# A change to a kernel

A Trainium2 kernel in Tile. Each change is traced through the code before it is run; then its result is given, and at the end why.

## The inputs

From the reference program:

~~~python
kernel_name = 'mk_gnn_preln_d1_gnn_r8_ca77dd'
_drawn_inputs = setup_inputs
def setup_inputs(seed: int=0):
    np.random.seed(seed)
    _w = jnp.asarray
    def _rec_inputs():
        import jax
        import jax.numpy as jnp
        _gk = jax.random.key(seed)
        x = -0.000202 + 1 * jax.random.normal(jax.random.fold_in(_gk, 1), (6250, 128), jnp.float32)
        src = jax.random.randint(jax.random.fold_in(_gk, 2), (200000,), 0, 6250, jnp.int32)
        dst = jnp.minimum((6250 * jax.random.uniform(jax.random.fold_in(_gk, 3), (200000,)) ** 2.0).astype(jnp.int32), 49999)
        _o = jnp.argsort(dst, stable=True)
        src = src[_o]
        dst = dst[_o]
        edge_attr_20 = jax.random.uniform(jax.random.fold_in(_gk, 11), (200000, 20), jnp.float32, 0.0, 1)
        edge_weight1 = jax.random.uniform(jax.random.fold_in(_gk, 13), (200000, 1), jnp.float32, 0.0, 1)
        return (x, src, dst, edge_attr_20, edge_weight1)
    x, src, dst, edge_attr_20, edge_weight1 = _rec_inputs()
    def _L0_gnn_setup():
        import jax, jax.numpy as jnp
        import numpy as np
        N_ATOMS = 6250
        N_PAIRS = 200000
        F = 128
        NF = 128
        RBF = 20
        LOG2 = float(np.log(2.0))
        def shifted_softplus(x):
            return jax.nn.softplus(x) - LOG2
        key = jax.random.key(seed)
        ks = jax.random.split(key, 12)
        inv = lambda n: 1.0 / np.sqrt(n)
        return {'atomic_embedding': jax.random.normal(ks[0], (N_ATOMS, F), jnp.float32), 'pair_indices': jax.random.randint(ks[1], (2, N_PAIRS), 0, N_ATOMS, jnp.int32), 'f_ij': jax.random.uniform(ks[2], (N_PAIRS, RBF), jnp.float32), 'f_ij_cutoff': jax.random.uniform(ks[3], (N_PAIRS, 1), jnp.float32), 'W_in': jax.random.normal(ks[4], (F, NF), jnp.float32) * inv(F), 'W_f1': jax.random.normal(ks[5], (RBF, NF), jnp.float32) * inv(RBF), 'b_f1': jnp.zeros((NF,), jnp.float32), 'W_f2': jax.random.normal(ks[6], (NF, NF), jnp.float32) * inv(NF), 'b_f2': jnp.zeros((NF,), jnp.float32), 'W_o1': jax.random.normal(ks[7], (NF, F), jnp.float32) * inv(NF), 'b_o1': jnp.zeros((F,), jnp.float32), 'W_o2': jax.random.normal(ks[8], (F, F), jnp.float32) * inv(F), 'b_o2': jnp.zeros((F,), jnp.float32)}
    _L0_gnn_all = _L0_gnn_setup()
    _L0_gnn_in = {k: v for k, v in _L0_gnn_all.items() if k in ('W_in', 'W_f1', 'b_f1', 'W_f2', 'b_f2', 'W_o1', 'b_o1', 'W_o2', 'b_o2')}
    del _L0_gnn_all
    return {'x': x, 'src': src, 'dst': dst, 'edge_attr_20': edge_attr_20, 'edge_weight1': edge_weight1, 'L0_gnn_W_in': _L0_gnn_in['W_in'], 'L0_gnn_W_f1': _L0_gnn_in['W_f1'], 'L0_gnn_b_f1': _L0_gnn_in['b_f1'], 'L0_gnn_W_f2': _L0_gnn_in['W_f2'], 'L0_gnn_b_f2': _L0_gnn_in['b_f2'], 'L0_gnn_W_o1': _L0_gnn_in['W_o1'], 'L0_gnn_b_o1': _L0_gnn_in['b_o1'], 'L0_gnn_W_o2': _L0_gnn_in['W_o2'], 'L0_gnn_b_o2': _L0_gnn_in['b_o2']}
def setup_inputs(seed=0):
    import zlib
    import numpy as np
    out = dict(_drawn_inputs(seed))
    spreads = {'L0_gnn_b_f1': (0.0, 0.1),
     'L0_gnn_b_f2': (0.0, 0.1),
     'L0_gnn_b_o1': (0.0, 0.1),
     'L0_gnn_b_o2': (0.0, 0.1)}
    factors = {}
    for name, (base, spread) in spreads.items():
        noise = np.random.default_rng([zlib.crc32(name.encode()), seed]).standard_normal(out[name].shape)
        drawn = base * np.exp(spread * noise) if base else spread * noise
        out[name] = jnp.asarray(drawn.astype(out[name].dtype))
    for name, factor in factors.items():
        out[name] = (out[name] * factor).astype(out[name].dtype)
    return out
~~~

## The kernel

This version passes the check below. Parts that the changes do not touch are left out, as marked.

~~~python
from contextlib import ExitStack
import concourse.bass as bass
import concourse.tile as tile
# ... lines 4 to 9 stand in the diff
F16 = mybir.dt.float16
AF = mybir.ActivationFunctionType
ALU = mybir.AluOpType
AX = mybir.AxisListType
PSUM = bass.MemoryType.PSUM
DRAM = bass.MemoryType.DRAM
SP = mybir.EngineType.SP
EPS = 1e-5
P = 128
SC = 1024
SEG = 512
GRP = 16
CAP = 32
OVC = 64
SLOTS = GRP * CAP + OVC
MP0 = 8
MPGAPS = (2, 2, 2, 3)
MPEND = 0
RND = 8
EXTRA = 0
RKQ = 8
UOFF = (2, 6)
SW = 16
LEARLY = 8
LLATE = 16
LCAP = 7
PW = 387
MW = 388
PREP_GAP = 9
TAIL_AHEAD = 5
WIN = 21
WSEG = 256
HB = 64
NR = 3 * WIN
NACC = 4
FPARTS = ((0, 3), (3, 2), (5, 1))
CQ = 16
EARLY_N = 256
ZMAX = 60.0
@with_exitstack
def tile_gnn(ctx: ExitStack, tc: tile.TileContext, x, fB, cT, srcT, srcr, dstr, win_, wf1, wf2, bias, bo1c, wo1,
             wo2, consts, ident, cmap, out, n_edges):
    nc = tc.nc
    N = out.shape[0]
    NP = x.shape[0]
    NB, RB, BE = fB.shape
    EP = NB * BE
    KF = 6 * RB
    K1 = KF + 3
    FE = RB * BE // P
    NSC = EP // SC
    HALF = NSC // 2
    spread = big(NSC)
    NCH = -(-n_edges // P)
    NQ = -(-NCH // 4)
    NPT = NP // P
    groups = node_groups(NP)
    tgroups = [(g * 512, min(4, (NP - g * 512) // P)) for g in range(-(-NP // 512))]
    NG = len(groups)
    caps = base_caps(NP, NSC)
    ACC_R = NP + P
    GN = NP // GRP
    ZR = 10 if ACC_R % 10 == 0 else 1
    ZL = 3
    K1_END, K2_END, K3_END = 2, 8, 140
    Z2, Z3 = [0,0,1,1,2,2,3,3,4,4], [5+2*j for j in range(10)]
    mpq = sorted_quads(NQ)
    mpi = {q: n for n, q in enumerate(mpq)}
    units = unit_its(mpq)
    splain = [q for q in range(NQ) if q not in mpi]
    plain = {q: n for n, q in enumerate(splain)}
    NS = len(splain)
    LB, LE = listed(NS) if spread else (0, 0)
    CE = min(128, EP // P) if spread else EP // P
    CB = min(4 * NS + 64, EP // P) if spread else 0
    lend = splain[LE - 1] if LE else 0
    scat = [0] * (NQ + 60)
    for q in splain:
        scat[q + (2 if LB <= plain[q] < LE else 4)] += min(4, NCH - 4 * q)
    NW = (LE - LB) // SW
# ... lines 90 to 97 left out
    cp = ctx.enter_context(tc.tile_pool(name="cp", bufs=1))
# ... lines 99 to 102 left out
    sp_ = edge.enter_context(tc.tile_pool(name="sp", bufs=4))
    ps = edge.enter_context(tc.tile_pool(name="ps", bufs=2, space=PSUM))
    accs = []
    for k in range(NACC):
        a_ = dp.tile([ACC_R + LR, P], F32, name=f"acc{k}")
        accs.append(a_)
# ... lines 109 to 129 left out
    wo1_sb = cp.tile([P, P], F32, name="wo1_sb")
# ... lines 131 to 143 left out
    for i in range(2):
        mo_ = cp.tile([P, 132], F32, name=f"mo{i}")
        mos.append(mo_)
# ... lines 147 to 166 left out
    def prep_stat(g):
# ... lines 168 to 175 left out
        nc.vector.tensor_scalar(var[:, :T], mv[:, :T, 1], EPS, None, op0=ALU.add)
# ... lines 177 to 183 left out
    def prep_norm(g):
# ... lines 185 to 189 left out
        nc.vector.tensor_scalar(rs[:, :T], rs[:, :T], -0.5, 1.5, op0=ALU.mult, op1=ALU.add)
        nc.vector.tensor_tensor(rs[:, :T], rs[:, :T], r0[:, :T], op=ALU.mult)
        xn = wk.tile([P, 2, P], F32, tag="rm", name="xn", bufs=1)
        for t in range(T):
            nc.vector.tensor_scalar(xn[:, t], x_sb[:, o // P + t], pst[g]["mv"][:, t, 0:1], rs[:, t:t + 1],
                                    op0=ALU.subtract, op1=ALU.mult)
# ... lines 196 to 213 left out
    def prep_x1(g):
        T = groups[g][1]
        x3 = wk.tile([P, 2, 3, P], BF16, tag="x3", name="x3", bufs=1)
        nc.scalar.copy(x3[:, :T, 0], pst[g]["xs"][:, :T])
        pst[g]["x3"] = x3
    def prep_rm(g):
        T = groups[g][1]
        rm = wk.tile([P, 2, P], F32, tag="rm", name="rm", bufs=1)
        nc.vector.tensor_tensor(rm[:, :T], pst[g]["xs"][:, :T], pst[g]["x3"][:, :T, 0], op=ALU.subtract)
        pst[g]["rm"] = rm
    def prep_x2(g):
        T = groups[g][1]
        nc.scalar.copy(pst[g]["x3"][:, :T, 1], pst[g]["rm"][:, :T])
    def prep_x3(g):
# ... lines 228 to 230 left out
        nc.vector.tensor_tensor(x3[:, :T, 2], pst[g]["rm"][:, :T], x3[:, :T, 1], op=ALU.subtract)
# ... lines 232 to 241 left out
    def fb_1(b):
        f3 = wk.tile([P, 3, FE], BF16, tag="f3", name="f3", bufs=2)
        nc.scalar.copy(f3[:, 0], fst[b]["f"])
        fst[b]["f3"] = f3
    def fb_2(b):
        nc.vector.tensor_reduce(fmax[:, b:b + 1], fst[b]["f"], axis=AX.X, op=ALU.max, apply_absolute_value=True)
        fr = wk.tile([P, FE], F32, tag="fr", name="fr", bufs=1)
        nc.vector.tensor_tensor(fr, fst[b]["f"], fst[b]["f3"][:, 0], op=ALU.subtract)
        fst[b]["fr"] = fr
    def fb_3(b):
        nc.scalar.copy(fst[b]["f3"][:, 1], fst[b]["fr"])
    def fb_4(b):
        f3 = fst[b]["f3"]
        nc.vector.tensor_tensor(f3[:, 2], fst[b]["fr"], f3[:, 1], op=ALU.subtract)
# ... lines 256 to 290 left out
    def s1_oh(q):
        if q % 2 == 0:
            rb = loads[q // 2][1]
            oh = wk.tile([P, 512], BF16, tag="oh", name="oh")
            v = slice(0, min(2, NQ - q) * HB)
            nc.vector.tensor_scalar(oh[v], rb[v], rowid[v], None, op0=ALU.is_equal)
            late["oh"] = oh
        st[q]["oh"] = late["oh"]
# ... lines 299 to 343 left out
    def l_scan(w):
        dup = lst["dup", w]
        j = sp_.tile([P, 4 * SW], F32, tag="lj", name="lj", bufs=1)
        nc.vector.tensor_tensor_scan(j, dup, dup, 0.0, op0=ALU.add, op1=ALU.max)
# ... lines 348 to 356 left out
    def l_index(w):
        n0 = 4 * (LB + SW * w)
        dup, j, pre = lst.pop(("dup", w)), lst.pop(("j", w)), lst.pop(("pre", w))[:, 0:1]
        row = sp_.tile([P, 4 * SW], F32, tag="lrow", name="lrow", bufs=1)
        nc.vector.tensor_scalar(row, j, pre, None, op0=ALU.add)
        oh = sp_.tile([P, P + LCAP + 1], BF16, tag="loh", name="loh", bufs=1)
        nc.vector.tensor_scalar(oh[:, :P + LCAP], iotl, pre, None, op0=ALU.is_equal)
        bad = sp_.tile([P, 4 * SW], F32, tag="lbad", name="lbad", bufs=1)
        nc.vector.tensor_scalar(bad, row, float(P), None, op0=ALU.is_gt)
        nc.vector.scalar_tensor_tensor(bad, j, float(LCAP), bad, op0=ALU.is_gt, op1=ALU.max)
        nc.vector.tensor_scalar(row, row, float(l_base(w) - 1), None, op0=ALU.add)
        nc.vector.scalar_tensor_tensor(j, row, trash, bad, op0=ALU.subtract, op1=ALU.mult)
        nc.vector.tensor_tensor(row, row, j, op=ALU.subtract)
        nc.vector.tensor_tensor(row, row, dup, op=ALU.mult)
# ... lines 371 to 373 left out
        lst["ji", w], lst["oh", w] = ji, oh
    def l_id(w):
# ... lines 376 to 382 left out
        two = sp_.tile([P, LCAP, 2], BF16, tag="ltwo", name="ltwo", bufs=1)
        nc.vector.tensor_copy(two[:, :, 0], own)
        nc.vector.tensor_tensor(two[:, :, 1], own, two[:, :, 0], op=ALU.subtract)
        lst["two", w] = two
    def l_place(w):
        t = ps.tile([P, 512], F32, tag="B", name="lid", bufs=4)
        oh, two = lst.pop(("oh", w)), lst.pop(("two", w))
        for k in range(LCAP):
            o = LCAP - 1 - k
            nc.tensor.matmul(t[:, 0:2], oh[:, o:o + P], two[:, k], start=(k == 0), stop=(k == LCAP - 1))
        lst["lid", w] = t
    def l_take(w):
        nc.vector.tensor_reduce(idl[:, w:w + 1], lst.pop(("lid", w))[:, 0:2], axis=AX.X, op=ALU.add)
# ... lines 396 to 417 left out
    def l_copy(j):
        s = sp_.tile([P, 132], F32, tag="os", name="os", bufs=4)
        nc.scalar.copy(s[:, :P + 1], mp["L", j].pop("sum")[:, :P + 1])
        mp["L", j]["os"] = s
    def l_ji(j):
        jd = sp_.tile([P, 2], F32, tag="ojd", name="ojd", bufs=3)
        nc.vector.tensor_scalar(jd[:, 0:1], idl[:, j:j + 1], trash, None, op0=ALU.subtract)
# ... lines 425 to 429 left out
    def s2_pe_x(q):
# ... lines 431 to 437 left out
        for c in range(4):
            nc.tensor.matmul(xg[:, c, :], st[q]["oh"][a:a + NR, c * P:(c + 1) * P], wn[a:a + NR, c // 2, :],
# ... lines 440 to 460 left out
    def s3_pe(q):
# ... lines 462 to 465 left out
        for h in range(2):
# ... lines 467 to 470 left out
            st[q]["p"].append(pp)
    def s3_copy(q, h):
# ... lines 473 to 476 left out
        nc.scalar.copy(st[q]["s"][:, 2 * h:2 * h + 2, :129], st[q]["p"][h][:, :, :129])
    def s3_idx(q):
# ... lines 479 to 483 left out
        if late.get("jg") != g:
# ... lines 485 to 487 left out
            nc.vector.tensor_scalar(late["jd"][:, :n16], srcT_sb[:, 16 * g:16 * g + n16], trash, None,
                                    op0=ALU.subtract)
# ... lines 490 to 510 left out
    def scatter(s, ji, rows=ACC_R):
        k = acc_of(sc_n[0])
        sc_n[0] += 1
        nc.gpsimd.indirect_dma_start(out=accs[k][:rows, :], out_offset=bass.IndirectOffsetOnAxis(ap=ji, axis=0), in_=s,
                                     in_offset=None, compute_op=ALU.add)
    rk = {}
    mp = {}
    def rank_group(r):
# ... lines 519 to 528 left out
        nc.vector.tensor_tensor(G[:, :nc4], ge[:, :nc4, :GRP], ge[:, :nc4, 1:], op=ALU.subtract)
        cnt = wk.tile([P, 4 * RKQ], F32, tag="cnt", name="cnt", bufs=1)
        nc.vector.tensor_reduce(cnt[:, :nc4], ge[:, :nc4, 1:GRP], axis=AX.X, op=ALU.add)
        loc = wk.tile([P, 4 * RKQ], F32, tag="loc", name="loc", bufs=1)
        nc.vector.scalar_tensor_tensor(loc[:, :nc4], cnt[:, :nc4], float(-GN), srcf, op0=ALU.mult, op1=ALU.add)
        ext = wk.tile([P, 4 * RKQ, 3], BF16, tag="ext", name="ext")
        nc.vector.memset(ext[:, :, 0], 0.0)
        nc.vector.tensor_scalar(ext[:, :nc4, 1], loc[:, :nc4], float(-(GN // 2)), None, op0=ALU.add)
# ... lines 537 to 550 left out
    def rank_own(r):
# ... lines 552 to 556 left out
        nc.vector.tensor_reduce(rank, pr, axis=AX.X, op=ALU.add)
# ... lines 558 to 564 left out
    def rank_slot(r):
# ... lines 566 to 569 left out
        nc.vector.scalar_tensor_tensor(a, rk[r]["cnt"], float(CAP), rk[r]["rank"], op0=ALU.mult, op1=ALU.add)
        t = wk.tile([P, 4 * RKQ], F32, tag="rt", name="rt", bufs=1)
        tn = t[:, :n]
        nc.vector.scalar_tensor_tensor(tn, po, float(GRP * CAP), a, op0=ALU.add, op1=ALU.subtract)
        nc.vector.tensor_tensor(tn, tn, ov, op=ALU.mult)
        nc.vector.tensor_tensor(a, a, tn, op=ALU.add)
        nc.vector.scalar_tensor_tensor(tn, po, float(OVC), ov, op0=ALU.is_ge, op1=ALU.mult)
        pos = wk.tile([P, 4 * RKQ], F32, tag="pos", name="pos")
        nc.vector.scalar_tensor_tensor(pos[:, :n], tn, 4096.0, a, op0=ALU.mult, op1=ALU.add)
# ... lines 579 to 590 left out
    def part_new(q):
        mp.setdefault(q, {})["pt"] = wk.tile([P, 4, PW], F32, tag="pt", name="pt")
        return mp[q]["pt"]
    def part_rem(q, k):
        pt = mp[q]["pt"]
        a = pt[:, :, (k - 1) * P:k * P]
        nc.vector.tensor_tensor(pt[:, :, k * P:(k + 1) * P], a, high(a), op=ALU.subtract)
        if k == 2:
            del st[q]
    def part_ext(q):
        r, j = divmod(mpi[q], RKQ)
        nc.scalar.copy(mp[q]["pt"][:, :, 3 * P:PW], rk[r]["ext"][:, 4 * j:4 * j + 4])
    def permute(q, s):
        t = ps.tile([P, 512], F32, tag="B", name="pq", bufs=4)
        for c in range(4):
            nc.tensor.matmul(t[:, :PW], mp[q]["pm"][:, c, s * P:(s + 1) * P], high(mp[q]["pt"][:, c:c + 1, :PW])[:, 0],
                             start=(c == 0), stop=(c == 3))
        mp[q]["q", s] = t
    def perm_out(q, s):
        mp[q]["ms", s] = wk.tile([P, MW], BF16, tag=f"ms{s}", name="mst", bufs=RND + max(EXTRA, 2 * s))
        nc.scalar.copy(mp[q]["ms", s][:, :PW], mp[q].pop(("q", s))[:, :PW])
    def over_pe(q):
# ... lines 613 to 615 left out
        for c in range(4):
            w = mp[q]["pm"][:, c, GRP * CAP:]
            pt = high(mp[q]["pt"][:, c:c + 1])[:, 0]
            nc.tensor.matmul(o[:, :P + 3], w, pt[:, 2 * P:PW], start=(c == 0), stop=False)
            nc.tensor.matmul(o[:, :P], w, pt[:, P:2 * P], start=False, stop=False)
            nc.tensor.matmul(o[:, :P], w, pt[:, :P], start=False, stop=(c == 3))
        mp[q]["po"] = t
    def over_out(q):
        h = mpi[q] % 2 * OVC
        mo = mos[mpi[q] // 2 % 2]
        nc.scalar.copy(mo[h:h + OVC, :P + 3], mp[q].pop("po")[h:h + OVC, :P + 3])
    def over_none(q):
        nc.vector.memset(mos[mpi[q] // 2 % 2][OVC:, :P + 3], 0.0)
    def over_idx(q):
        mo = mos[mpi[q] // 2 % 2]
        so = sp_.tile([P, 1], F32, tag="ovs", name="ovs", bufs=3)
        nc.vector.scalar_tensor_tensor(so, mo[:, P + 2:P + 3], float(GN), mo[:, P + 1:P + 2], op0=ALU.mult, op1=ALU.add)
# ... lines 633 to 646 left out
        nc.vector.tensor_scalar(eq, mp[q].pop("row")[:, :P], mp[q]["so"], None, op0=ALU.is_equal)
# ... lines 648 to 652 left out
    def over_copy(q):
        s = sp_.tile([P, 132], F32, tag="os", name="os", bufs=4)
        nc.scalar.copy(s[:, :P + 4], mp[q].pop("sum")[:, :P + 4])
# ... lines 656 to 665 left out
    def unit_oh(r, s, h):
        qs = round_quads(mpq, r)
        for q in qs[:len(qs) // 2] if h == 0 else qs[len(qs) // 2:]:
# ... lines 669 to 671 left out
            mp[q]["oh"] = so
    un = {}
    def unit_pe(r, s):
        ts = []
        for g in range(4):
            t = ps.tile([P, 512], F32, tag="B", name="un", bufs=4)
            ts.append(t)
        qs = round_quads(mpq, r)
        for q in qs:
            for k in range(3):
                for g in range(4):
                    v = slice(g * CAP, (g + 1) * CAP)
                    nc.tensor.matmul(ts[g][:, :GN], mp[q]["ms", s][v, k * P:(k + 1) * P], mp[q]["oh"][v],
                                     start=(q == qs[0] and k == 0), stop=(q == qs[-1] and k == 2))
        un[r, s] = ts
    def unit_evac(r, s):
        for g, t in enumerate(un.pop((r, s))):
# ... lines 689 to 692 left out
            else:
                nc.vector.tensor_tensor(v, t[:, :GN], v, op=ALU.add)
# ... lines 695 to 707 left out
    def load_idx(s, lo, hi, tag, **kw):
        dst_sb = wk.tile([HALF, hi - lo], I32, tag=tag, name="dst_sb", **kw)
        nc.sync.dma_start(dst_sb, dstr[s * HALF:(s + 1) * HALF, lo:hi])
        src_i = wk.tile([HALF, hi - lo], I32, tag=tag, name="src_i", **kw)
        nc.sync.dma_start(src_i, srcr[s * HALF:(s + 1) * HALF, lo:hi])
        idx[s, lo] = (dst_sb, src_i)
# ... lines 714 to 724 left out
    def src_cast(s, lo, hi, eng, tag, **kw):
        s16 = wk.tile([HALF, hi - lo], I16, tag=tag, name="s16", **kw)
        eng.tensor_copy(s16, idx[s, lo][1])
        nc.sync.dma_start(src16[s * HALF:(s + 1) * HALF, lo:hi], s16)
    with tc.manual_schedule():
# ... lines 730 to 734 left out
        for i in range(3):
            ft_ = cp.tile([P, SC], BF16, name=f"ft{i}")
            fts.append(ft_)
# ... lines 738 to 766 left out
        def split3(dst, src, rows, c0, tag):
# ... lines 768 to 770 left out
            nc.vector.tensor_tensor(r, src, p[:, 0], op=ALU.subtract)
            nc.vector.tensor_copy(p[:, 1], r)
            nc.vector.tensor_tensor(p[:, 2], r, p[:, 1], op=ALU.subtract)
            nc.vector.tensor_scalar(dst, p[:, 0], con[:rows, c0:c0 + 1], None, op0=ALU.mult)
            for k in range(1, 3):
                nc.vector.scalar_tensor_tensor(dst, p[:, k], con[:rows, c0 + k:c0 + k + 1], dst, op0=ALU.mult,
                                               op1=ALU.add)
        def rel(s, lo, hi, tag, **kw):
            dst_sb = idx[s, lo][0]
            k0, k1 = lo // WSEG, hi // WSEG
            b_ = base_i[:, s, k0:k1]
            nc.vector.tensor_scalar(b_, dst_sb[:, ::WSEG], con[:HALF, 5 + s:6 + s], 0.0, op0=ALU.min, op1=ALU.max)
            rel_f = wk.tile([HALF, hi - lo], F32, tag="f3", name="rel_f", bufs=2)
            nc.vector.tensor_tensor(
                rel_f.rearrange("p (h e) -> p h e", e=WSEG), dst_sb.rearrange("p (h e) -> p h e", e=WSEG),
                b_.unsqueeze(2).to_broadcast([HALF, k1 - k0, WSEG]), op=ALU.subtract)
            rel_b = wk.tile([HALF, hi - lo], BF16, tag=tag, name="rel_b", **kw)
            nc.vector.tensor_scalar(rel_b, rel_f, 255.0, None, op0=ALU.min)
            nc.sync.dma_start(reld[s * HALF:(s + 1) * HALF, lo:hi], rel_b)
# ... lines 790 to 803 left out
        rel0 = rel(0, 0, SC, "pt")
# ... lines 805 to 808 left out
        src_cast(0, 0, SC, nc.gpsimd, "pt")
# ... lines 810 to 821 left out
        for i in range(2):
            m_ = cp.tile([P, 4, 132], F32, name=f"m{i}")
            nc.vector.tensor_copy(m_[:, :, 128:129], wgt.unsqueeze(1).to_broadcast([P, 4, 1]))
            ms.append(m_)
# ... lines 826 to 829 left out
        nc.vector.tensor_scalar(iotl, iotw[:, GN // 2:GN // 2 + P + LCAP], float(LCAP - 1), None, op0=ALU.subtract)
# ... lines 831 to 836 left out
        def at(i, point, fn, *a):
            hooks.setdefault((i, point), []).append((fn, a))
# ... lines 839 to 849 left out
        def half_load(k):
            t_ = wk.tile([HALF, 2, SEG], I32, tag="pm", name="half")
            v = slice(k * SEG, (k + 1) * SEG)
# ... lines 853 to 855 left out
        def half_piece(k):
            lo, hi = k * SEG, (k + 1) * SEG
            r = rel(1, lo, hi, "x3", bufs=1)
            src_cast(1, lo, hi, nc.vector, "h", bufs=1)
# ... lines 860 to 896 left out
        def late_loads():
            nc.sync.dma_start(bo2b, bias[1:2, :].to_broadcast([P, P]))
            nc.sync.dma_start(bo1_sb, bo1c)
            nc.sync.dma_start(wo1_sb, wo1)
# ... lines 901 to 908 left out
        def late_add():
            nc.vector.tensor_tensor(bo2b, bo2b, late["bps"][:, 0], op=ALU.add)
# ... lines 911 to 943 left out
        def r0_add(g):
# ... lines 945 to 947 left out
            nc.vector.tensor_tensor(v, u, v, op=ALU.add)
        def x_bias(t):
            n = min(4, NPT - t)
            v = x_sb[:, t:t + n]
            nc.vector.tensor_tensor(v, v, bo2b.unsqueeze(1).to_broadcast([P, n, P]),
                                    op=ALU.add)
# ... lines 954 to 1132 left out
    flagi = cp.tile([1, 2], I32, name="flagi")
    nc.vector.tensor_scalar(flagi[:, 0:1], flag1, 0.0, float(NCH), op0=ALU.is_gt, op1=ALU.mult)
    nc.vector.tensor_copy(flagi[:, 1:2], zcol[0:1, 3:4])
    anew = nc.values_load(flagi[:, 1:2], min_val=0, max_val=1, skip_runtime_bounds_check_because="0 or 1")
    with tc.For_i(0, anew, 1):
        nc.vector.memset(accT, 0.0)
        for k in range(1, NACC):
            for j in range(ZR):
                zero_piece(nc.sync, k, j)
    trips = nc.values_load(flagi[:, 0:1], min_val=0, max_val=NCH,
                           skip_runtime_bounds_check_because="0 or the number of chunks")
    with tc.For_i(0, trips, 1) as ci:
        dcol = wk.tile([P, 1], I32, bufs=1, tag="dcol", name="dcol")
        nc.sync.dma_start(dcol, dstr.rearrange("s (e o) -> (s e) o", o=1)[bass.ds(ci * P, P), :])
        rcol = wk.tile([P, 1], BF16, bufs=1, tag="rcol", name="rcol")
        nc.sync.dma_start(rcol, reld.rearrange("s (e o) -> (s e) o", o=1)[bass.ds(ci * P, P), :])
        scol = wk.tile([P, 1], I32, bufs=1, tag="scol", name="scol")
        nc.sync.dma_start(scol, srcr.rearrange("s (e o) -> (s e) o", o=1)[bass.ds(ci * P, P), :])
        ccol = wk.tile([P, 1], F32, bufs=1, tag="ccol", name="ccol")
        nc.sync.dma_start(ccol, cT[:, bass.ds(ci, 1)])
        xcol = wk.tile([P, 1], BF16, bufs=1, tag="xcol", name="xcol")
        cm = wk.tile([1, 1], I32, bufs=1, tag="cm", name="cm")
        nc.sync.dma_start(cm, cmap[0:1, bass.ds(ci, 1)])
        _, (cr,) = nc.values_load_multi_w_load_instructions(
            cm, engines=[SP], min_val=0, max_val=EP // P - 1,
            skip_runtime_bounds_check_because="a column of the table")
        nc.sync.dma_start(xcol, dropd[:, bass.ds(cr, 1)])
        sb = wk.tile([P, P], I32, bufs=1, tag="oeq", name="fsb")
        nc.sync.dma_start(sb, srcr.rearrange("s e -> (s e)")[bass.ds(ci * P, P)].unsqueeze(0).to_broadcast([P, P]))
        ft = wk.tile([P, P], BF16, tag="oh", name="fft")
        nc.vector.memset(ft[96:P, :], 1.0)
        fsel = fsd.rearrange("b g (r e) -> b (g r) e", r=RB)
        for g, m in FPARTS:
            nc.sync.dma_start(ft[g * RB:(g + m) * RB, :], fsel[bass.ds(ci // (BE // P), 1), :m * RB,
                                                               bass.ds((ci % (BE // P)) * P, P)]
                              .rearrange("o m e -> (o m) e"))
        x3 = wk.tile([P, 3, P], BF16, tag="pt", name="fx3")
        nc.gpsimd.indirect_dma_start(out=x3.rearrange("p k f -> p (k f)"), out_offset=None,
                                     in_=tab.rearrange("(n k) f -> n (k f)", k=3),
                                     in_offset=bass.IndirectOffsetOnAxis(ap=dcol[:, 0:1], axis=0))
        ok = wk.tile([P, 4], F32, bufs=1, tag="ok", name="ok")
        nc.vector.tensor_scalar(ok[:, 0:1], rcol, float(WIN), None, op0=ALU.is_ge)
        nc.vector.tensor_scalar(ok[:, 1:2], rcol, 0.0, None, op0=ALU.is_lt)
        nc.vector.tensor_tensor(ok[:, 2:3], ok[:, 0:1], ok[:, 1:2], op=ALU.add)
        nc.vector.tensor_tensor(ok[:, 2:3], ok[:, 2:3], zcol[:, 3:4], op=ALU.max)
        nc.vector.scalar_tensor_tensor(ok[:, 3:4], ok[:, 2:3], xcol, ccol, op0=ALU.max, op1=ALU.mult)
        xw = wk.tile([P, P], F32, bufs=1, tag="rm", name="fxw")
        nc.vector.tensor_tensor(xw, x3[:, 0], x3[:, 1], op=ALU.add)
        nc.vector.tensor_tensor(xw, xw, x3[:, 2], op=ALU.add)
        z = ps.tile([P, P], F32, tag="A", name="fz", bufs=4)
        nc.tensor.matmul(z, ws, ft[:K1, :], start=True, stop=True)
        e = wk.tile([P, P], F32, tag="a", name="fe")
        nc.scalar.activation(e, z, AF.Abs)
        nc.scalar.activation(e, e, AF.Exp, scale=-1.0)
        nc.scalar.activation(e, e, AF.Ln, bias=half, scale=0.5)
        a = wk.tile([P, P], F32, tag="a", name="fa")
        nc.vector.scalar_tensor_tensor(a, z, 0.0, e, op0=ALU.max, op1=ALU.add)
        W = ps.tile([P, P], F32, tag="A", name="fW", bufs=4)
        nc.tensor.matmul(W, onesb[HB:], b2rep[HB:, 0, :], start=True, stop=False)
        nc.tensor.matmul(W, a, w2, start=False, stop=True)
        m = wk.tile([P, 132], F32, tag="xc", name="fm")
        nc.vector.tensor_copy(m[:, 128:129], wgt)
        nc.vector.scalar_tensor_tensor(m[:, :P], W, ok[:, 3:4], xw, op0=ALU.mult, op1=ALU.mult)
        eq = wk.tile([P, P], F32, tag="eq", name="feq", bufs=3)
        nc.vector.tensor_tensor(eq, sb, scol.to_broadcast([P, P]), op=ALU.is_equal)
        pp = ps.tile([P, 132], F32, tag="B", name="fpp", bufs=4)
        nc.tensor.matmul(pp[:, :129], eq, m[:, :129], start=True, stop=True)
        s = wk.tile([P, P], F32, bufs=1, tag="dg", name="fs")
        nc.scalar.copy(s, pp[:, :P])
        dlt = wk.tile([P, 2], F32, bufs=1, tag="dlt", name="dlt")
        nc.vector.tensor_scalar(dlt[:, 0:1], scol, trash, None, op0=ALU.subtract)
        nc.vector.scalar_tensor_tensor(dlt[:, 1:2], pp[:, 128:129], wgt2, dlt[:, 0:1], op0=ALU.is_lt, op1=ALU.mult)
        ji = wk.tile([P, 1], I32, bufs=1, tag="fji", name="fji")
        nc.vector.tensor_scalar(ji, dlt[:, 1:2], trash, None, op0=ALU.add)
        nc.gpsimd.indirect_dma_start(out=accs[1][:, :], out_offset=bass.IndirectOffsetOnAxis(ap=ji[:, 0:1], axis=0),
                                     in_=s, in_offset=None, compute_op=ALU.add)
    edge.close()
    la = ctx.enter_context(tc.tile_pool(name="la", bufs=TAIL_AHEAD + 2))
    tk = ctx.enter_context(tc.tile_pool(name="tk", bufs=3))
    pt = ctx.enter_context(tc.tile_pool(name="pt", bufs=2, space=PSUM))
# ... lines 1213 to 1218 stand in the diff
            nc.sync.dma_start(t_[:, :T], accs[k][o:o + T * P, :].rearrange("(t p) f -> p t f", p=P))
            tl.setdefault(g, {})[k] = t_
        def t_sum1(g):
            T = tgroups[g][1]
            a2 = tl[g][2]
            nc.gpsimd.tensor_tensor(a2[:, :T], a2[:, :T], tl[g][3][:, :T], op=ALU.add)
        def t_sum2(g):
            T = tgroups[g][1]
            a1 = tl[g][1]
            eng = nc.vector if g % 2 else nc.gpsimd
            eng.tensor_tensor(a1[:, :T], a1[:, :T], tl[g][2][:, :T], op=ALU.add)
        def t_tp(g):
            tp = pt.tile([P, 4, P], F32, tag="tp", name="tp")
            for t in range(tgroups[g][1]):
                nc.tensor.transpose(tp[:, t, :], tl[g][1][:, t, :], idt)
            tl[g]["tp"] = tp
        def t_cp(g):
            o, w = tgroups[g][0], tgroups[g][1] * P
            oT = tk.tile([P, 512], F32, tag="oT", name="oT")
            nc.vector.tensor_tensor(oT[:, :w], tl[g]["tp"].rearrange("p t f -> p (t f)")[:, :w], accT[:, o:o + w],
                                    op=ALU.add)
            tl[g]["oT"] = oT
# ... lines 1241 to 1247 stand in the diff
            z = tl[g]["z"]
            e = tk.tile([P, 512], F32, tag="e", name="te")
            nc.scalar.activation(e[:, :w], z[:, :w], AF.Abs, bias=bo1_sb)
            nc.scalar.activation(e[:, :w], e[:, :w], AF.Exp, scale=-1.0)
            l = tk.tile([P, 512], F32, tag="l", name="tl")
            nc.scalar.activation(l[:, :w], e[:, :w], AF.Ln, bias=half, scale=0.5)
            tl[g]["l"] = l
        def t_act(g):
            w = tgroups[g][1] * P
            a = tk.tile([P, 512], F32, tag="a", name="ta")
            nc.vector.scalar_tensor_tensor(a[:, :w], tl[g]["z"][:, :w], nbo1, tl[g]["l"][:, :w], op0=ALU.max,
                                           op1=ALU.add)
            tl[g]["act"] = a
        def t_y(g):
            y = pt.tile([P, 4, P], F32, tag="y", name="ty")
            for t in range(tgroups[g][1]):
                nc.tensor.matmul(y[:, t, :], tl[g]["act"][:, t * P:(t + 1) * P], wo2_sb, start=True, stop=True)
            tl[g]["y"] = y
        def t_out(g):
            o, T = tgroups[g]
            w = T * P
            y = tk.tile([P, 4, P], F32, tag="yo", name="yo")
            nc.vector.tensor_tensor(y[:, :T], tl[g]["y"][:, :T], x_sb[:, o // P:o // P + T, :], op=ALU.add)
            full = min(T, max(0, (N - o) // P))
            if full:
                nc.sync.dma_start(out[o:o + full * P, :].rearrange("(t p) f -> p t f", p=P), y[:, :full])
            rest = min(N - o, w) - full * P
            if rest > 0:
                nc.sync.dma_start(out[o + full * P:o + full * P + rest, :], y[:rest, full, :])
            del tl[g]
        for g in range(min(TAIL_AHEAD, TG)):
            for k in (1, 2, 3):
                t_load(g, k)
        for j in range(-1, TG + 4):
            if TAIL_AHEAD <= j + TAIL_AHEAD < TG:
                for k in (1, 2, 3):
                    t_load(j + TAIL_AHEAD, k)
            if j + 1 < TG:
                t_sum1(j + 1)
                t_sum2(j + 1)
            if 0 <= j < TG:
                t_tp(j)
            if 0 <= j - 1 < TG:
                t_cp(j - 1)
                t_z(j - 1)
            if 0 <= j - 3 < TG:
                t_act(j - 3)
                t_y(j - 3)
            if 0 <= j - 1 < TG:
                t_ln(j - 1)
            if 0 <= j - 4 < TG:
                t_out(j - 4)
def sorted_quads(nq):
    qs, q = [], MP0
    while q < nq - MPEND:
        qs.append(q)
        q += MPGAPS[(len(qs) - 1) % len(MPGAPS)]
    return qs if len(qs) % RND <= EXTRA else qs[:len(qs) // RND * RND]
def round_quads(qs, r):
    last = len(qs) // RND - 1
    return qs[r * RND:] if r == last else qs[r * RND:(r + 1) * RND]
def unit_slots(qs, r):
    if r == len(qs) // RND - 1:
        return [qs[-1] + 6 + 2 * s for s in range(4)]
    per, end = sum(MPGAPS), qs[RND * r + RND - 1] + 5
    return [i for i in range(end, end + 4 * per) if (i - MP0) % per in UOFF][:4]
def listed(ns):
    k = (ns - LEARLY - LLATE) // SW
    b = (ns - LLATE - SW * k) // 4 * 4
    return b, b + SW * k
def unit_its(qs):
    return {i for r in range(len(qs) // RND) for i in unit_slots(qs, r)}
def clear(i, busy, n=1):
    while any(i + k in busy for k in range(n)):
        i += 1
    return i
def node_groups(n):
    first = min(EARLY_N, n)
    return [(0, first // P)] + [(o, min(2, (n - o) // P)) for o in range(first, n, 256)]
def big(n_sc):
# ... lines 1328 to 1331 left out
def base_caps(n, n_sc):
    groups = node_groups(n)
    caps = []
    for s in range(n_sc):
# ... lines 1336 to 1341 left out
        caps.append(ready - WIN)
# ... lines 1343 to 1406 left out
def kernel(**inputs):
# ... lines 1408 to 1413 left out
    for name, a in _layout(inputs).items():
        a = np.ascontiguousarray(a)
        arrays[f"in_{name}_dram"] = a
        args.append(nc.dram_tensor(f"in_{name}_dram", a.shape, mybir.dt.from_np(a.dtype), kind="ExternalInput").ap())
    args.append(nc.dram_tensor("out_0_dram", (n_nodes, P), F32, kind="ExternalOutput").ap())
# ... lines 1419 to 1422 left out
~~~

## The check

Each version is built for the chip and then run in the instruction-level simulator with its race detector on. The run must end, and the outputs must be finite and agree with the reference within bounds. A version can fail by a data race, a semaphore race, a deadlock, NaN or inf, wrong values, a read of memory that it has not written, or a refusal by the build. The simulator fills memory that was never written with NaN and refuses most reads of bytes that still belong to an earlier tile. Tile gives a tile its slot at its first write; tiles of one tag take their slots in the order in which the code first writes them, while other ready work may be reordered; a deadlock over slots is found when the kernel is built.

## Change 1, to the kernel above

~~~diff
--- before.py
+++ after.py
@@ -4,6 +4,7 @@
 from concourse import mybir
 from concourse._compat import with_exitstack
 F32 = mybir.dt.float32
+F32R = mybir.dt.float32r
 BF16 = mybir.dt.bfloat16
 I32 = mybir.dt.int32
 I16 = mybir.dt.int16
@@ -1213,6 +1214,10 @@
     with tc.manual_schedule():
         tl = {}
         TG = len(tgroups)
+        w1h = tk.tile([P, P], F32R, name="w1h", bufs=1)
+        w1l = tk.tile([P, P], F32R, name="w1l", bufs=1)
+        nc.scalar.copy(w1h, wo1_sb)
+        nc.vector.tensor_tensor(w1l, wo1_sb, w1h, op=ALU.subtract)
         def t_load(g, k):
             o, T = tgroups[g]
             t_ = la.tile([P, 4, P], F32, tag=f"a{k}", name="ta_in")
@@ -1241,7 +1246,26 @@
         def t_z(g):
             w = tgroups[g][1] * P
             z = pt.tile([P, 512], F32, tag="z", name="tz", bufs=4)
-            nc.tensor.matmul(z[:, :w], wo1_sb, tl[g]["oT"][:, :w], start=True, stop=True)
+            hi = tk.tile([P, 512], F32R, name="oh", bufs=2)
+            lo = tk.tile([P, 512], F32R, name="ol", bufs=2)
+            nc.scalar.copy(hi[:, :w], tl[g]["oT"][:, :w])
+            nc.vector.tensor_tensor(lo[:, :w], tl[g]["oT"][:, :w], hi[:, :w], op=ALU.subtract)
+            zs = [z]
+            if g == 0:
+                for k in range(3):
+                    z_ = pt.tile([P, 512], F32, tag="z", name="tz", bufs=4)
+                    zs.append(z_)
+                for k in range(4):
+                    v = slice(32 * k, 32 * k + 32)
+                    nc.tensor.matmul(zs[k][:, :w], w1l[v], lo[v, :w], start=True, stop=(k > 0))
+            else:
+                nc.tensor.matmul(z[:, :w], w1l, lo[:, :w], start=True, stop=False)
+            nc.tensor.matmul(z[:, :w], w1l, hi[:, :w], start=False, stop=False)
+            nc.tensor.matmul(z[:, :w], w1h, lo[:, :w], start=False, stop=False)
+            nc.tensor.matmul(z[:, :w], w1h, hi[:, :w], start=False, stop=True)
+            for z_ in zs[1:]:
+                nc.vector.tensor_copy(hi[:, :w], z_[:, :w])
+                nc.vector.tensor_tensor(z[:, :w], z[:, :w], hi[:, :w], op=ALU.add)
             tl[g]["z"] = z
         def t_ln(g):
             w = tgroups[g][1] * P
~~~

### Trace

1. The diff, hunk by hunk.
 - Header: adds the name `F32R`.
 - Tail preamble: adds `w1h` and `w1l`, [128,128] F32R in pool `tk`, bufs=1. ScalarE writes `w1h` from `wo1_sb`; VectorE writes `w1l`.
 - `t_z`: one F32 matmul becomes `hi` and `lo` ([128,512] F32R, bufs=2) plus four products. At g == 0 three extra tiles of tag "z" are taken, with four K=32 matmuls, then a `tensor_copy` into `hi` and an in-place add on `z` for each extra tile.

2. Who writes the sources? `wo1_sb` is filled by `nc.sync.dma_start(wo1_sb, wo1)` in `late_loads`, and the earlier code read the same tile as the stationary operand in `t_z`. `w1h` is written whole by `nc.scalar.copy(w1h, wo1_sb)` before `w1l` reads it. Both have bufs=1 and are allocated once, so no later tile takes their slots. `oT` is written on `[:, :w]` by `t_cp`, which is called just before `t_z` with the same g. `hi` and `lo` are written and read on the same `:w`. No unwritten columns are read.

3. Shapes. `NP` is the row count of `x`; the padding lines are left out. With 6250 nodes, the least padding to 128 rows gives 6272, hence 13 groups: twelve of w=512 and a last one of w=128. A [128,512] fp32 output is 2048 bytes, exactly one bank. The moving width is at most 512. Both operands of every new matmul are F32R, and each was produced by an engine write into an F32R tile. The K=32 slices start at 0, 32, 64 and 96, and the Trainium skill's TensorE page allows row tiles at those starts. `unit_pe` already uses slices up to partition 96, with one bank per row group.

4. PSUM space. Pool `pt` has tags tp (2 banks), z (4) and y (2): eight banks before and after. The extra tiles use the same tag with bufs=4, so there is no growth.

5. Can row tiles collide in a bank? The g == 0 loop issues `nc.tensor.matmul(zs[k][:, :w], w1l[v], lo[v, :w], start=True, stop=(k > 0))`. k=0 writes `z`, while k=1, 2 and 3 write three other tiles. Two live tiles have different slots, each a whole bank, so four concurrent row tiles write four banks. The PSUM page warns of different row tiles in one bank; here no two of the four share one.

6. The next write to `z` is the full `w1l` by `hi` matmul. Can it overlap the k=0 tile? It uses all 128 rows, row group 0 included, so it is not a disjoint row tile running beside k=0. The TensorE page states that matmuls start and complete in program order. Row tiles 1 to 3 may still be draining, but into other banks. The fallback loop has the same shape: `onesb[HB:]` and then the full-height `a` both go into `W`. That closes the bank conflict.

7. Accumulation flags.
 - k=0 has start=True, stop=False on `z`, with M=128, so all four quadrants of that bank are cleared and written.
 - The three full products then have start=False, and the last has stop=True.
 - Each of `zs[1..3]` is a group of one, with start and stop both True, in its own bank; no start there clears bits of `z`.
 - For g > 0 the first product has start=True.

 All columns `:w` are covered by each product, so no stale bits are added to.

8. The fold. `nc.vector.tensor_copy(hi[:, :w], z_[:, :w])` overwrites `hi` after PE has read it in the second and fourth products. Tile tracks write-after-read on a tile, so VectorE waits for PE. The add has `z` in PSUM and `hi` in SBUF: one PSUM tensor input, an fp32 PSUM output and a start on partition 0, which is legal. The in-place add reads and writes the same elements in the same order. Successive folds reuse `hi` on VectorE and are tracked dependencies. `t_ln` and `t_act` read `z` later in the code, so they wait for the last add.

9. Slots of tag "z" at g == 0. First writes are in the order z, z1, z2, z3, matching the allocation order; four slots suffice and all are free at j=1. The extra tiles' last readers are the three copies inside this same `t_z(0)`, so no later call is needed to free them.

10. Does `t_z(1)` at j=2 find a slot? `z(0)` stays live until `t_act(0)` at j=3. If slots were handed out in strict rotation, the fifth allocation would wait for `z(0)`. ScalarE's `t_ln(1)` would then wait on `z(1)`, `hi(2)` would queue behind it, and VectorE's `lo(2)`, coded before `t_act(0)` in j=3, would wait on `hi(2)`: a ring. But Tile allocates slots from a pool of free ones, and three are free once the copies are done. `z(1)` therefore takes one of those with a wait on VectorE, and that VectorE work depends only on g=0 products.

11. Steady state. At j=3 `t_z(2)` precedes `t_act(0)`, so z(0), z(1) and z(2) are live: three of four. At j=4 z(1), z(2) and z(3) are live. At the last trips, j=13 issues `t_z(12)` with z(10) and z(11) live. No shortage.

12. Slots of `hi` and `lo`, bufs=2. `hi(2)` at j=3 needs `hi(0)`, whose last readers are g=0 matmuls and the three adds, all coded at j=1. `lo(2)` needs only g=0 matmuls. ScalarE's order at j=2 is hi(1), ln(1). ln(1) waits for PE z(1), which waits for lo(1), which waits for hi(1), already ahead of it. No ring.

13. Values. `hi` + `lo` and `w1h` + `w1l` split each operand, and all four cross products are summed. The four K=32 pieces at g == 0 cover partitions 0 to 127 once, so their sum is the full `w1l` by `lo` product. Rounding `z_` to F32R in `hi` touches only this smallest term. Whatever F32R rounding does, the residual is of second order. The result stays close to the F32 product.

14. Space in SBUF. `w1h` and `w1l` add 1024 bytes, `hi` and `lo` 4 × 2048 = 8192: 9216 bytes per partition. `la` (7 × 3 × 2048 = 43008) and the old `tk` (five tags × 3 × 2048 = 30720) open after `edge.close()`. The released edge pools hold, among others, four `ms` tags of 8, 10, 12 and 14 tiles of 776 bytes, about 34 KB, besides `pt`, `pm` and many more. The exact total cannot be formed, as the pool lines are partly left out, but the tail has freed space to grow into. The default tags of `hi` and `lo` match no other `tk` tag (w1h, w1l, oT, e, l, a, yo).

15. Weighing. No fault is certain or shown. The riskiest new access is the full matmul into `z` after a row-tile write to the same bank, closed by the shared row group and PE program order. Next is the slot demand of four "z" tiles at g == 0, closed by the copies that free three of them before `t_z(1)`. The forecast is that this version passes, with the unseen space total and the slot policy as the remaining doubt.

Verdict before the run: it passes the check (chance of passing: 77 in 100).

### Result

The version passed the check.

## Why change 1 passed

A near version failed with a data race:

~~~text
PsumBankConflict: PSUM bank conflict (core 0): PE WRITE(tz_41669) and the earlier PE WRITE(tz_41669) both use PSUM bank 2, partitions 0-31, and nothing orders them: the earlier instruction is PE instruction #34381 and engine PE is only synchronized with PE instructions through #34376. PSUM collision: two Tensor Engine matmuls from different row tiles (stationary operands at SBUF partitions 0 and 32, tiling mode 32x128) write the same PSUM bank quadrant (partitions 0-127 and 0-127) without ordering. The PE array runs different row tiles of one tiling mode concurrently; on trn2 this is NRT error 1004 (PSUM_COLLISION) at 4 or more fp32 columns per matmul and silently wrong sums at 1-2 columns.
[cut]
~~~

From that version to this one:

~~~diff
--- before.py
+++ after.py
@@ -1251,10 +1251,20 @@
             nc.scalar.copy(hi[:, :w], tl[g]["oT"][:, :w])
             nc.vector.tensor_tensor(lo[:, :w], tl[g]["oT"][:, :w], hi[:, :w], op=ALU.subtract)
-            for k in range(4):
-                v = slice(32 * k, 32 * k + 32)
-                nc.tensor.matmul(z[:, :w], w1l[v], lo[v, :w], start=(k == 0), stop=False)
+            zs = [z]
+            if g == 0:
+                for k in range(3):
+                    z_ = pt.tile([P, 512], F32, tag="z", name="tz", bufs=4)
+                    zs.append(z_)
+                for k in range(4):
+                    v = slice(32 * k, 32 * k + 32)
+                    nc.tensor.matmul(zs[k][:, :w], w1l[v], lo[v, :w], start=True, stop=(k > 0))
+            else:
+                nc.tensor.matmul(z[:, :w], w1l, lo[:, :w], start=True, stop=False)
             nc.tensor.matmul(z[:, :w], w1l, hi[:, :w], start=False, stop=False)
             nc.tensor.matmul(z[:, :w], w1h, lo[:, :w], start=False, stop=False)
             nc.tensor.matmul(z[:, :w], w1h, hi[:, :w], start=False, stop=True)
+            for z_ in zs[1:]:
+                nc.vector.tensor_copy(hi[:, :w], z_[:, :w])
+                nc.vector.tensor_tensor(z[:, :w], z[:, :w], hi[:, :w], op=ALU.add)
             tl[g]["z"] = z
         def t_ln(g):
~~~

The easiest place to break is the g == 0 block, where the product `w1l` by `lo` is split into four K=32 matmuls. They use `v = slice(32 * k, 32 * k + 32)`, so their stationary operands start at SBUF partitions 0, 32, 64 and 96: four row tiles of one tiling mode, which the PE array runs concurrently.

The near version sent all four to `z[:, :w]`. Its message names two such writes, operands at partitions 0 and 32, mode 32x128, both in PSUM bank 2 with nothing ordering them.

Here the output is `zs[k][:, :w]`. `zs` holds `z` and three further tiles of tag "z", each [128,512] F32, 2048 bytes, one whole bank, and all four are live together under bufs=4. No two row tiles share a bank. For g > 0 the product is one full-height matmul.

The partial sums are joined afterwards by `nc.vector.tensor_copy(hi[:, :w], z_[:, :w])` and the add into `z`, one PSUM input each, ordered by the tile dependencies.

The deciding rule comes from the message and from the Trainium skill's PSUM page: different row tiles may not access one bank at the same time, and software must keep them apart.

On a chip. No chip run of this version is shown, and a pass in the simulator leaves that open.

The trace in hindsight. The forecast was right; step 5 decided it, matching one bank to each row tile. Step 13 goes beyond the printed code in "Rounding `z_` to F32R in `hi` touches only this smallest term. Whatever F32R rounding does, the residual is of second order": the first half holds, the second assumes that F32R rounds only at the engine writes and that the matmul adds no rounding of its own, which no printed line gives. Step 6 gives two reasons: the shared row group is the one that separates the k=0 tile and the next product from the refused pair, and, as the run shows, the checker accepts it; program order alone does not clear writes of different row tiles of one tiling mode to the same PSUM bank quadrant, since the near version had it too and was refused. The other counts hold: 13 groups under the least padding, 8 banks, three of four "z" slots live in the steady state, 9216 bytes. Steps 10 and 14 rested on slot policy and left-out pool lines; the pass settles both doubts for the build.

To carry over. When a matmul is split by contraction rows into K=32 pieces at different start partitions and nothing orders the pieces, check that no two pieces write the same PSUM bank quadrant (here each piece writes its own bank), and that the partial sums are added later by another engine.
